# A change to a kernel

A Trainium2 kernel in raw Bass. Each change is traced through the code before it is run; then its result is given, and at the end why.

## The inputs

The reference program's inputs, by name, type and shape:

~~~text
x: float32 [128, 128, 256]
adj: float32 [128, 128]
L0_gnn_w_qkv: float32 [256, 768]
L0_gnn_w_proj: float32 [256, 256]
L0_gnn_b_proj: float32 [256]
L0_gnn_ln_gamma: float32 [256]
L0_gnn_ln_beta: float32 [256]
L1_gnn_Wq: float32 [256, 256]
L1_gnn_Wk: float32 [256, 256]
L1_gnn_Wv: float32 [256, 256]
L2_gnn_W: float32 [256, 256]
L2_gnn_a: float32 [512, 1]
L2_gnn_beta: float32 [1]
L3_gnn_weight: float32 [256, 256]
L3_gnn_bias: float32 [256]
~~~

## The kernel

This version passes the check below. Parts that the changes do not touch are left out, as marked.

~~~python
import numpy as np
import concourse.bass as bass
from concourse import mybir
from contextlib import ExitStack
def gnn_stack(nc, x, adj, adj_t, w_qkv, w_proj, b_proj, gamma, beta_ln, w_q, w_k, w_v_t,
              w_gat, a_gat, beta_gat, w_out, b_out, out):
    f32 = mybir.dt.float32
    f32r = mybir.dt.float32r
    bf16 = mybir.dt.bfloat16
    ALU = mybir.AluOpType
    ACT = mybir.ActivationFunctionType
    AX = mybir.AxisListType
    B, N, D = x.shape
    H = 8
    HD = D // H
    C = D // 128
    PAIRS = B // 2
    RG = 128 // HD
    HC = H // RG
    W33 = HD + 1
    SCALE = float(HD) ** -0.5
    EPS = 1e-5
    MASKED = -1e30
    STREAMS = 6
# ... lines 25 to 27 left out
    with ctx:
        def sb(name, shape, dt=f32):
            return ctx.enter_context(nc.sbuf_tensor(name, shape, dt))
        def sem(name):
            return ctx.enter_context(nc.semaphore(name))
# ... lines 33 to 42 left out
        w_out_sb = sb("w_out_sb", [128, C, D])
        w_qk_sb = sb("w_qk_sb", [128, C, D])
        w_qkv_p = parts("w_qkv", [128, C, 3 * D])
        w_proj_p = parts("w_proj", [128, C, D])
        w_v_p = parts("w_v", [128, C, D])
        w_gat_p = parts("w_gat", [128, C, D])
        w_out_p = parts("w_out", [128, C, D])
        w_qk_p = parts("w_qk", [128, C, D])
        a_gat_bc = sb("a_gat_bc", [128, 2, D])
        b_proj_bc = sb("b_proj_bc", [128, D])
        gamma_bc = sb("gamma_bc", [128, D])
# ... lines 54 to 59 stand in the diff
        ones = sb("ones", [128, 1])
        minus_half = sb("minus_half", [128, 2])
        eps = sb("eps", [128, 2])
        turn = sb("turn", [1, 1])
        x0 = sb("x0", [128, 2, 2, D])
# ... lines 65 to 71 stand in the diff
        LN_O = 4
        stats = sb("stats", [128, NORMS, 2, 6])
        mean_var = sb("mean_var", [128, NORMS, 2, 2])
        var_eps = sb("var_eps", [128, NORMS, 2])
        rstd = sb("rstd", [128, NORMS, 2])
        shift3 = sb("shift3", [128, 2])
# ... lines 78 to 84 stand in the diff
        neg_max = sb("neg_max", [128, BC, RG])
        probs = sb("probs", [128, BC, RG, N])
        probs_t = sb("probs_t", [128, BC, RG, N])
        inv_sum = sb("inv_sum", [128, 2, H])
        o_heads = sb("o_heads", [128, 2, D])
        o_t = parts("o_t", [128, 2, C, N])
# ... lines 91 to 93 left out
        g_t = sb("g_t", [128, C, 2 * N])
        v1 = sb("v1", [128, 2, D])
        rel = sb("rel", [128, 2, N])
        rel_sq = sb("rel_sq", [128, 2, N])
# ... lines 98 to 104 stand in the diff
        e_leaky = sb("e_leaky", [128, 2, N])
        e_mask = sb("e_mask", [128, 2, N])
        e_neg_max = sb("e_neg_max", [128, 2])
# ... lines 108 to 118 stand in the diff
        bank4 = ctx.enter_context(nc.psum_tensor("bank4", [128, 512], f32))
        bank5 = ctx.enter_context(nc.psum_tensor("bank5", [128, 512], f32))
        bank6 = ctx.enter_context(nc.psum_tensor("bank6", [128, 512], f32))
        bank7 = ctx.enter_context(nc.psum_tensor("bank7", [128, 512], f32))
        const_in = sem("const_in")
        x_in = [sem(f"x_in{i}") for i in range(2)]
# ... lines 125 to 130 stand in the diff
        ln_eps = [sem(f"ln_eps{k}") for k in range(NORMS)]
        ln_rstd = [sem(f"ln_rstd{k}") for k in range(NORMS)]
        z_ready = [sem(f"z_ready{k}") for k in range(3)]
        h_t_psum = [sem(f"h_t_psum{k}") for k in range(3)]
        h_hi_ready = [sem(f"h_hi_ready{k}") for k in range(3)]
        h_lo_ready = [sem(f"h_lo_ready{k}") for k in range(3)]
        xb_ready, h1_full_ready = sem("xb_ready"), sem("h1_full_ready")
        q_psum, k_psum, v0_psum = sem("q_psum"), sem("k_psum"), sem("v0_psum")
        q_ready, k_ready, v0_ready = sem("q_ready"), sem("k_ready"), sem("v0_ready")
        scores_psum, max_ready = sem("scores_psum"), sem("max_ready")
        probs_ready, probs_t_psum, probs_t_ready = sem("probs_ready"), sem("probs_t_psum"), sem("probs_t_ready")
        heads_psum, inv_sum_ready, o_heads_ready = sem("heads_psum"), sem("inv_sum_ready"), sem("o_heads_ready")
        o_t_psum, o_hi_ready, o_lo_ready = sem("o_t_psum"), sem("o_hi_ready"), sem("o_lo_ready")
        o_psum, o_ready = sem("o_psum"), sem("o_ready")
        o_res_ready, o_gam_ready, x1_ready = sem("o_res_ready"), sem("o_gam_ready"), sem("x1_ready")
        g_psum, g_ready, v1_psum, v1_ready = sem("g_psum"), sem("g_ready"), sem("v1_psum"), sem("v1_ready")
# ... lines 147 to 161 stand in the diff
        block = ctx.enter_context(nc.Block())
        def done(p, n=1):
            return (p + 1) * n
        def wait_before(eng, s, p, n=1):
            if not isinstance(p, int) or p > 0:
                eng.wait_ge(s, p * n)
# ... lines 168 to 177 left out
        def both(row):
            return row[:].unsqueeze(1).to_broadcast([128, 2, row.shape[-1]])
# ... lines 180 to 200 left out
        def _(sp):
# ... lines 202 to 205 left out
            def step(t, par, load, store):
                p1, p5 = t - 1, t - 5
                peeled = isinstance(t, int)
                if load:
                    sp.wait_ge(z_ready[0], done(p1))
                    sp.wait_ge(xb_ready, done(p1))
                    sp.dma_start(x0[:, 1 - par], x_pairs[p1 + 2] if peeled else x_pairs[bass.ds(p1 + 2, 1)][0])\
                      .then_inc(x_in[1 - par], 16)
                if store:
                    sp.wait_ge(x4_ready, done(p5))
                    sp.dma_start(out_pairs[p5] if peeled else out_pairs[bass.ds(p5, 1)][0],
                                 x4[:, 1 - par]).then_inc(x_out[1 - par], 16)
# ... lines 218 to 227 left out
        def _(pe):
            def product(dst, lhs_t, rhs, pick_l, pick_r):
                terms = [(c, a, b) for c in range(C) for a, b in ((0, 0), (0, 1), (1, 0))]
                for n, (c, a, b) in enumerate(terms):
                    last = pe.matmul(dst, pick_l(lhs_t[a], c), pick_r(rhs[b], c),
                                     start=n == 0, stop=n == len(terms) - 1)
                return last
            def transposes(dst, src, k):
                for b in range(2):
                    for c in range(C):
                        last = pe.transpose(dst[:, (c * 2 + b) * N:(c * 2 + b + 1) * N],
                                            src[:, b, c * 128:(c + 1) * 128], ident[:])
                last.then_inc(h_t_psum[k], 1)
            def rows(dst, h, w, w0, signal):
                for b in range(2):
                    last = product(dst[:, b * D:(b + 1) * D], h, w,
                                   lambda a, c: a[:, c, b * N:(b + 1) * N], lambda a, c: a[:, c, w0:w0 + D])
                last.then_inc(signal, 1)
# ... lines 246 to 256 left out
            pe.wait_ge(ident_made, 2)
# ... lines 258 to 260 left out
            def step(t, par, on):
                p0, p1, p2, p3, p4, p5 = [t - s for s in range(STREAMS)]
                entry, front, middle, relation, gat, last_layer = on
                peeled = isinstance(t, int)
                on_before = streams(t - 1) if peeled else on
                def transpose_probs(s):
                    pe.wait_ge(probs_ready, done(p2, BC) - (BC - 1 - s))
                    for r in range(RG):
                        last = pe.transpose(mid[:, s, r * N:(r + 1) * N], probs[:, s, r], ident[:])
                    last.then_inc(probs_t_psum, 1)
                def scores(b):
                    for hc in range(HC):
# ... lines 273 to 279 stand in the diff
                    pe.wait_ge(probs_t_ready, done(p2, BC) - HC * (1 - b))
                    for h in range(H):
                        last = pe.matmul(mid[:, b, h * W33:(h + 1) * W33], probs_t[:, b * HC + h // RG, h % RG],
                                         v0[:, par, b, h], start=True, stop=True)
                    last.then_inc(heads_psum, 1)
# ... lines 285 to 299 stand in the diff
                    if on_before[3]:
                        wait_before(pe, x2_ready, p3, 2)
# ... lines 302 to 314 stand in the diff
                if last_layer:
                    pe.wait_ge(h3_ready, done(p5))
                    if on_before[0]:
                        pe.wait_ge(h_lo_ready[0], done(p1))
                    elif on_before[3]:
                        wait_before(pe, v1_ready, p3)
                    else:
                        wait_before(pe, x4_ready, p5)
                    for c in range(C):
                        for b in range(2):
                            last = pe.matmul(bank7[:, (c * 2 + b) * N:(c * 2 + b + 1) * N],
                                             h3[:, b, c * 128:(c + 1) * 128], adj_t_sb[:], start=True, stop=True)
# ... lines 327 to 355 stand in the diff
                    last.then_inc(s2_psum, 1)
                if relation:
                    pe.wait_ge(h_hi_ready[1], done(p3))
                    pe.wait_ge(h_lo_ready[1], done(p3))
                    columns(bank5, w_qk_p, 0, h_t[1], g_psum)
                if middle:
                    transpose_probs(3)
                if relation:
                    if last_layer:
                        pe.wait_ge(x4_ready, done(p5))
                    elif entry or on_before[0]:
                        pe.wait_ge(h_lo_ready[0], done(p1))
                    rows(bank7, h_t[1], w_v_p, 0, v1_psum)
                if relation:
                    pe.wait_ge(g_ready, done(p3))
                    for b in range(2):
                        for c in range(C):
# ... lines 373 to 392 stand in the diff
                    elif on_before[3]:
                        wait_before(pe, x2_ready, p3, 2)
                    pe.wait_ge(v1_ready, done(p3))
                    pe.wait_ge(rel_ready, done(p3))
# ... lines 397 to 413 stand in the diff
                        pe.wait_ge(v1_ready, done(p3))
# ... lines 415 to 420 stand in the diff
            act.wait_ge(const_in, ALL_CONSTS)
            for w, (hi, _) in SPLIT[:-1]:
                act.activation(hi[:], w[:], ACT.Copy).then_inc(w_hi_ready, 1)
            act.wait_ge(folded, 1)
            act.activation(w_qk_sb[:], bank4[:], ACT.Copy).then_inc(folded_ready, 1)
            act.activation(w_qk_p[0][:], bank4[:], ACT.Copy).then_inc(w_hi_ready, 1)
            def step(t, par, on):
                p0, p1, p2, p3, p4, p5 = [t - s for s in range(STREAMS)]
                entry, front, middle, relation, gat, last_layer = on
                def relu_hi(k, p, bank, users):
                    act.wait_ge(h_t_psum[k], done(p))
                    for psum in users:
                        wait_before(act, psum, p)
                    act.activation(h_t[k][0][:], bank[:], ACT.Relu).then_inc(h_hi_ready[k], 1)
                def exps(s):
                    if s % 2 == 0:
                        act.wait_ge(max_ready, done(p2, 2) - (1 - s // 2))
                    wait_before(act, probs_t_psum, p2, BC)
                    for r in range(RG):
                        last = act.activation(probs[:, s, r], mid[:, s, r * N:(r + 1) * N], ACT.Exp,
                                              bias=neg_max[:, s, r:r + 1])
                    last.then_inc(probs_ready, 1)
                def copy_probs_t(s):
# ... lines 444 to 485 stand in the diff
                    act.wait_ge(s2_psum, done(p4))
                    for b in range(2):
                        act.activation(e_sum[:, b], bank4[:, 256 + b * N:256 + (b + 1) * N], ACT.Identity,
                                       bias=s_sb[:, b, 0:1]).then_inc(e_sum_ready, 1)
                if front:
                    act.wait_ge(k_psum, done(p1))
                    for r in range(RG):
                        at = slice(r * HD, (r + 1) * HD)
# ... lines 494 to 505 stand in the diff
                if middle:
                    copy_probs_t(3)
                if relation:
                    act.wait_ge(v1_psum, done(p3))
                    act.activation(v1[:], bank7[:], ACT.Copy).then_inc(v1_ready, 1)
# ... lines 511 to 536 stand in the diff
                    dve.wait_ge(folded_ready, 1)
                dve.tensor_tensor(lo[:], w[:], hi[:].bitcast(f32), ALU.subtract).then_inc(w_lo_ready, 1)
            def moments(k, p, src):
                wait_before(dve, ln_rstd[k], p)
                for b in range(2):
                    dve.bn_stats(stats[:, k, b], src[:, b]).then_inc(ln_stats[k], 1)
                dve.wait_ge(ln_stats[k], done(p, 2))
                dve.memset(turn[:], 0.0)
                for b in range(2):
                    dve.bn_aggr(mean_var[:, k, b], stats[:, k, b]).then_inc(ln_moments[k], 1)
            def normalize(k, p, dst, src, signal):
                dve.wait_ge(ln_rstd[k], done(p))
                for b in range(2):
                    last = dve.tensor_scalar(dst[:, b], src[:, b], mean_var[:, k, b, 0:1], rstd[:, k, b:b + 1],
                                             ALU.subtract, ALU.mult)
                last.then_inc(signal, 1)
            def relu_lo(k, p, bank):
                dve.wait_ge(h_hi_ready[k], done(p))
                dve.scalar_tensor_tensor(h_t[k][1][:].rearrange("p c n -> p (c n)"), bank[:], 0.0,
                                         h_t[k][0][:].rearrange("p c n -> p (c n)").bitcast(f32),
                                         ALU.max, ALU.subtract).then_inc(h_lo_ready[k], 1)
            def step(t, par, on):
                p0, p1, p2, p3, p4, p5 = [t - s for s in range(STREAMS)]
                entry, front, middle, relation, gat, last_layer = on
                def maxima(half):
                    dve.wait_ge(scores_psum, done(p2, 2) - (1 - half))
                    if half == 0:
                        wait_before(dve, probs_ready, p2, BC)
# ... lines 565 to 570 stand in the diff
                    dve.wait_ge(o_psum, done(p3))
# ... lines 572 to 588 stand in the diff
                    dve.wait_ge(o_res_ready, done(p3))
                    for b in range(2):
                        dve.scalar_tensor_tensor(x1[:, 1 - par, b], o_gam[:, b], rstd[:, LN_O, b:b + 1], o_res[:, b],
                                                 ALU.mult, ALU.add).then_inc(x1_ready, 1)
                if gat:
                    relu_lo(2, p4, bank4)
                if relation:
                    dve.wait_ge(x1_ready, done(p3, 2))
                    moments(1, p3, x1[:, 1 - par])
                if last_layer:
                    dve.wait_ge(y_hi_ready, done(p5))
                    dve.tensor_tensor(y_t[1][:].rearrange("p c n -> p (c n)"), bank7[:],
                                      y_t[0][:].rearrange("p c n -> p (c n)").bitcast(f32), ALU.subtract)\
                       .then_inc(y_lo_ready, 1)
# ... lines 603 to 608 stand in the diff
                    for b in range(2):
                        for j in range(2):
                            dve.tensor_tensor_reduce(out=s_prod[:, b, j], in0=hw[:, b], in1=a_gat_bc[:, j],
                                                     scale=1.0, scalar=0.0, op0=ALU.mult, op1=ALU.add,
                                                     accum_out=s_sb[:, b, j:j + 1]).then_inc(s_ready, 1)
                if last_layer:
                    dve.wait_ge(y_psum, done(p5))
                    dve.wait_ge(x3b_ready, done(p5))
                    if not isinstance(t, int) or p5 > 1:
                        dve.wait_ge(x_out[1 - par], 8 * (p5 - (1 - par)))
                    dve.tensor_tensor(x4[:, 1 - par], bank7[:].rearrange("p (b d) -> p b d", b=2), x3b[:], ALU.add)\
                       .then_inc(x4_ready, 1)
                if entry:
                    dve.wait_ge(x_in[par], 8 * (p0 - par + 2))
                    moments(0, p0, x0[:, par])
                if gat:
                    dve.wait_ge(e_sum_ready, done(p4, 2))
                    dve.scalar_tensor_tensor(e_leaky[:], e_sum[:], 0.2, e_sum[:], ALU.mult, ALU.max)\
                       .then_inc(e_leaky_ready, 1)
                if entry:
                    wait_before(dve, h_t_psum[0], p0)
                    normalize(0, p0, z[0], x0[:, par], z_ready[0])
                if gat:
                    dve.wait_ge(e_mask_ready, done(p4))
# ... lines 633 to 701 stand in the diff
            for m in (ident, ident_b):
                pool.memset(m[:], 0.0).then_inc(idents_zeroed, 1)
            pool.memset(ones[:], 1.0).then_inc(fills_made, 1)
            pool.memset(minus_half[:], -0.5).then_inc(fills_made, 1)
            pool.memset(eps[:], EPS).then_inc(fills_made, 1)
            pool.memset(v0[:, :, :, :, HD:W33], 1.0).then_inc(fills_made, 1)
            pool.memset(k_diag[:], 0.0).then_inc(fills_made, 1)
            pool.wait_ge(idents_zeroed, 2)
            for m in (ident, ident_b):
                pool.affine_select(out=m[:], in_=m[:], compare_op=ALU.not_equal, fill=1.0, base=0,
# ... lines 712 to 717 stand in the diff
                pool.wait_ge(ln_eps[k], done(p))
                pool.tensor_tensor(rstd[:, k], var_eps[:, k], minus_half[:], ALU.pow).then_inc(ln_rstd[k], 1)
            def step(t, par, on):
                p0, p1, p2, p3, p4, p5 = [t - s for s in range(STREAMS)]
                entry, front, middle, relation, gat, last_layer = on
                if relation:
# ... lines 724 to 726 left out
                    pool.tensor_tensor(o_res[:], o[:], xb[:, 1 - par], ALU.add).then_inc(o_res_ready, 1)
                if relation:
                    inverse_root(LN_O, p3, done(p3, 2))
                if front:
                    pool.wait_ge(x_in[1 - par], 8 * (p1 - (1 - par) + 2))
                    if relation:
                        pool.wait_ge(o_res_ready, done(p3))
                    pool.tensor_tensor(xb[:, 1 - par], x0[:, 1 - par], both(beta_ln_bc), ALU.add).then_inc(xb_ready, 1)
                if relation:
                    wait_before(pool, z_ready[1], p3)
                    inverse_root(1, p3, done(p3, 2))
# ... lines 738 to 744 stand in the diff
                    pool.tensor_tensor(h_t[1][1][:], h_t1_full[:], h_t[1][0][:].bitcast(f32), ALU.subtract)\
                        .then_inc(h_lo_ready[1], 1)
                if entry:
                    wait_before(pool, z_ready[0], p0)
                    inverse_root(0, p0, done(p0, 2))
                if gat:
                    pool.wait_ge(e_leaky_ready, done(p4))
                    pool.tensor_tensor(e_mask[:], e_leaky[:], both(adj_sb), ALU.mult).then_inc(e_mask_ready, 1)
                if relation:
                    pool.wait_ge(rel_ready, done(p3))
                    wait_before(pool, sum_sq_psum, p3)
                    pool.tensor_tensor(rel_sq[:], rel[:], rel[:], ALU.mult).then_inc(rel_sq_ready, 1)
                    pool.wait_ge(sum_sq_ready, done(p3))
                    wait_before(pool, x2_ready, p3, 2)
                    pool.tensor_tensor(inv_norm[:], sum_sq[:], minus_half[:], ALU.pow).then_inc(inv_norm_ready, 1)
                if gat:
                    wait_before(pool, h3_ready, p4)
                    inverse_root(3, p4, done(p4, 2))
                if relation:
                    wait_before(pool, z_ready[2], p3)
# ... lines 765 to 799 left out
~~~

## The check

Each version is built for the chip and then run in the instruction-level simulator with its race detector on. The run must end, and the outputs must be finite and agree with the reference within bounds. A version can fail by a data race, a semaphore race, a deadlock, NaN or inf, wrong values, a read of memory that it has not written, or a refusal by the build. The simulator fills memory that was never written with NaN and refuses most reads of bytes that still belong to an earlier tile. The race detector takes semaphore waits and drains, with what follows from them, as order. Queue order serves between TensorE's matmuls and transposes, except in the row-tile case below; on another engine it does not order a compute instruction's write after an earlier compute instruction's read, whatever the distance. It also counts as data races, when nothing orders them, two engines on one PSUM bank and 32-partition quadrant, reads included; two matmuls from different row tiles of one tiling mode into one bank and quadrant; and two Pool instructions in which different Q7 cores both read or both write the same 16 partitions, the cores being counted from each operand's start partition. A wait on an engine's compute instruction covers its earlier compute instructions. Most reads of SBUF or PSUM bytes last written under another tensor's name are refused, padding included.

## Change 1, to the kernel above

~~~diff
--- before.py
+++ after.py
@@ -54,6 +54,8 @@
         beta_ln_bc = sb("beta_ln_bc", [128, D])
         b_out_bc = sb("b_out_bc", [128, D])
         beta_gat_bc = sb("beta_gat_bc", [128, 1])
+        beta_ident = sb("beta_ident", [128, 128])
+        b_out_less = sb("b_out_less", [128, D])
         ident = sb("ident", [128, 128])
         ident_b = sb("ident_b", [128, 128], bf16)
         mask_b = sb("mask_b", [128, N], bf16)
@@ -65,7 +67,7 @@
         xb = sb("xb", [128, 2, 2, D])
         x1 = sb("x1", [128, 2, 2, D])
         x2 = sb("x2", [128, 2, 2, D])
-        x3 = sb("x3", [128, 2, 2, D])
+        x3_up = sb("x3_up", [128, 2, 2, D])
         x3b = sb("x3b", [128, 2, D])
         x4 = sb("x4", [128, 2, 2, D])
         NORMS = 5
@@ -78,7 +80,7 @@
         z = [sb(f"z{k}", [128, 2, D]) for k in range(3)]
         h_t = [parts(f"h_t{k}", [128, C, 2 * N]) for k in range(3)]
         h_t1_full = sb("h_t1_full", [128, C, 2 * N])
-        q_t = sb("q_t", [128, HC, 2 * N])
+        q_t = sb("q_t", [128, 2, HC, 2 * N])
         k_diag = sb("k_diag", [128, HC, RG, 2 * N])
         v0 = sb("v0", [128, 2, 2, H, W33])
         BC = 2 * HC
@@ -98,7 +100,6 @@
         sum_sq = sb("sum_sq", [128, 2])
         inv_norm = sb("inv_norm", [128, 2])
         hw = sb("hw", [128, 2, D])
-        hw_beta = sb("hw_beta", [128, 2, D])
         s_prod = sb("s_prod", [128, 2, 2, D])
         s_sb = sb("s_sb", [128, 2, 2])
         e_sum = sb("e_sum", [128, 2, N])
@@ -108,11 +109,10 @@
         att = sb("att", [128, 2, N])
         att_sum = sb("att_sum", [128, 2])
         att_inv = sb("att_inv", [128, 2])
+        att_norm = sb("att_norm", [128, 2, N])
         att_t = sb("att_t", [128, 2, N])
-        u = sb("u", [128, 2, D])
-        u_neg = sb("u_neg", [128, 2, D])
         u_exp = sb("u_exp", [128, 2, D])
-        x2_neg = sb("x2_neg", [128, 2, D])
+        x2_exp = sb("x2_exp", [128, 2, D])
         h3 = sb("h3", [128, 2, D])
         y_t = parts("y_t", [128, C, 2 * N])
         mid = ctx.enter_context(nc.psum_tensor("mid", [128, BC, 512], f32))
@@ -125,6 +125,7 @@
         x_out = [sem(f"x_out{i}") for i in range(2)]
         idents_zeroed, ident_made, fills_made = sem("idents_zeroed"), sem("ident_made"), sem("fills_made")
         mask_made, folded, folded_ready = sem("mask_made"), sem("folded"), sem("folded_ready")
+        gat_consts_made = sem("gat_consts_made")
         w_hi_ready, w_lo_ready = sem("w_hi_ready"), sem("w_lo_ready")
         ln_stats = [sem(f"ln_stats{k}") for k in range(NORMS)]
         ln_moments = [sem(f"ln_moments{k}") for k in range(NORMS)]
@@ -147,15 +148,13 @@
         rel_psum, rel_ready, rel_sq_ready = sem("rel_psum"), sem("rel_ready"), sem("rel_sq_ready")
         sum_sq_psum, sum_sq_ready, inv_norm_ready = sem("sum_sq_psum"), sem("sum_sq_ready"), sem("inv_norm_ready")
         rel_v_psum, x2_ready = sem("rel_v_psum"), sem("x2_ready")
-        hw_psum, hw_ready, hw_beta_ready, s_ready = (
-            sem("hw_psum"), sem("hw_ready"), sem("hw_beta_ready"), sem("s_ready"))
+        hw_psum, hw_ready, s_ready = sem("hw_psum"), sem("hw_ready"), sem("s_ready")
         s2_psum, e_sum_ready, e_leaky_ready, e_mask_ready, e_max_ready = (
             sem("s2_psum"), sem("e_sum_ready"), sem("e_leaky_ready"), sem("e_mask_ready"), sem("e_max_ready"))
-        att_ready, att_inv_ready, att_t_psum, att_t_ready = (
-            sem("att_ready"), sem("att_inv_ready"), sem("att_t_psum"), sem("att_t_ready"))
-        att_h_psum, u_ready, u_neg_ready, u_exp_ready, x2_neg_ready, x3_ready, x3b_ready = (
-            sem("att_h_psum"), sem("u_ready"), sem("u_neg_ready"), sem("u_exp_ready"),
-            sem("x2_neg_ready"), sem("x3_ready"), sem("x3b_ready"))
+        att_ready, att_inv_ready, att_norm_ready, att_t_psum, att_t_ready = (
+            sem("att_ready"), sem("att_inv_ready"), sem("att_norm_ready"), sem("att_t_psum"), sem("att_t_ready"))
+        u_psum, u_exp_ready, x2_exp_ready, x3_ready, x3b_ready = (
+            sem("u_psum"), sem("u_exp_ready"), sem("x2_exp_ready"), sem("x3_ready"), sem("x3b_ready"))
         shift3_ready, h3_ready, y_t_psum, y_hi_ready, y_lo_ready, y_psum, x4_ready = (
             sem("shift3_ready"), sem("h3_ready"), sem("y_t_psum"), sem("y_hi_ready"), sem("y_lo_ready"),
             sem("y_psum"), sem("x4_ready"))
@@ -273,7 +272,7 @@
                         s = b * HC + hc
                         pe.matmul(mid[:, s], ident_b[:], mask_b[:].unsqueeze(1).to_broadcast([128, RG, N]),
                                   start=True, stop=False)
-                        last = pe.matmul(mid[:, s], q_t[:, hc, b * N:(b + 1) * N],
+                        last = pe.matmul(mid[:, s], q_t[:, par, hc, b * N:(b + 1) * N],
                                          k_diag[:, hc, :, b * N:(b + 1) * N], start=False, stop=True)
                     last.then_inc(scores_psum, 1)
                 def heads_times_values(b):
@@ -285,15 +284,8 @@
                 if middle:
                     pe.wait_ge(q_ready, done(p2))
                     pe.wait_ge(k_ready, done(p2))
-                    wait_before(pe, o_heads_ready, p2)
+                    wait_before(pe, o_heads_ready, p2, 2)
                     scores(0)
-                if relation:
-                    pe.wait_ge(o_hi_ready, done(p3))
-                    pe.wait_ge(o_lo_ready, done(p3))
-                    for b in range(2):
-                        last = product(mid[:, 3, b * D:(b + 1) * D], o_t, w_proj_p,
-                                       lambda a, c: a[:, b, c], lambda a, c: a[:, c])
-                    last.then_inc(o_psum, 1)
                 if front:
                     pe.wait_ge(h_hi_ready[0], done(p1))
                     pe.wait_ge(h_lo_ready[0], done(p1))
@@ -302,13 +294,23 @@
                     elif on_before[1]:
                         wait_before(pe, k_ready, p1)
                     columns(bank6, w_qkv_p, 0, h_t[0], q_psum)
+                if relation:
+                    pe.wait_ge(o_hi_ready, done(p3))
+                    pe.wait_ge(o_lo_ready, done(p3))
+                    for b in range(2):
+                        last = product(mid[:, 3, b * D:(b + 1) * D], o_t, w_proj_p,
+                                       lambda a, c: a[:, b, c], lambda a, c: a[:, c])
+                    last.then_inc(o_psum, 1)
+                if front:
+                    pe.wait_ge(q_ready, done(p1))
+                    rows(bank6, h_t[0], w_qkv_p, 2 * D, v0_psum)
                 if middle:
                     wait_before(pe, o_lo_ready, p2)
                     wait_before(pe, o_ready, p2)
                     scores(1)
                 if gat:
                     pe.wait_ge(z_ready[2], done(p4))
-                    wait_before(pe, u_ready, p4)
+                    wait_before(pe, x3_ready, p4)
                     transposes(bank4, z[2], 2)
                 if middle:
                     transpose_probs(0)
@@ -327,29 +329,26 @@
                     last.then_inc(y_t_psum, 1)
                 if middle:
                     transpose_probs(1)
-                if front:
-                    pe.wait_ge(q_ready, done(p1))
-                    rows(bank6, h_t[0], w_qkv_p, 2 * D, v0_psum)
                 if gat:
                     pe.wait_ge(h_hi_ready[2], done(p4))
                     pe.wait_ge(h_lo_ready[2], done(p4))
                     rows(bank4, h_t[2], w_gat_p, 0, hw_psum)
-                if relation:
-                    pe.wait_ge(z_ready[1], done(p3))
-                    wait_before(pe, sum_sq_ready, p3)
-                    transposes(bank5, z[1], 1)
                 if last_layer:
                     pe.wait_ge(y_hi_ready, done(p5))
                     pe.wait_ge(y_lo_ready, done(p5))
                     rows(bank7, y_t, w_out_p, 0, y_psum)
-                if middle:
-                    transpose_probs(2)
+                if relation:
+                    pe.wait_ge(z_ready[1], done(p3))
+                    wait_before(pe, sum_sq_ready, p3)
+                    transposes(bank5, z[1], 1)
                 if front:
                     pe.wait_ge(v0_ready, done(p1))
                     columns(bank6, w_qkv_p, D, h_t[0], k_psum)
+                if middle:
+                    transpose_probs(2)
                 if gat:
                     pe.wait_ge(s_ready, done(p4, 4))
-                    pe.wait_ge(hw_beta_ready, done(p4))
+                    pe.wait_ge(hw_ready, done(p4))
                     for b in range(2):
                         last = pe.transpose(bank4[:, 256 + b * N:256 + (b + 1) * N],
                                             s_sb[:, b, 1:2].to_broadcast([128, 128]), ident[:])
@@ -373,20 +372,13 @@
                             last = pe.matmul(bank5[:, b * N:(b + 1) * N], h_t1_full[:, c, b * N:(b + 1) * N],
                                              g_t[:, c, b * N:(b + 1) * N], start=c == 0, stop=c == C - 1)
                     last.then_inc(rel_psum, 1)
-                if gat:
-                    pe.wait_ge(att_ready, done(p4, 2))
-                    for b in range(2):
-                        last = pe.transpose(bank4[:, b * N:(b + 1) * N], att[:, b], ident[:])
+                if middle:
+                    heads_times_values(0)
+                if gat:
+                    pe.wait_ge(att_norm_ready, done(p4, 2))
+                    for b in range(2):
+                        last = pe.transpose(bank4[:, b * N:(b + 1) * N], att_norm[:, b], ident[:])
                     last.then_inc(att_t_psum, 1)
-                if middle:
-                    heads_times_values(0)
-                if gat:
-                    pe.wait_ge(att_t_ready, done(p4))
-                    for b in range(2):
-                        last = pe.matmul(bank4[:, b * D:(b + 1) * D], att_t[:, b], hw[:, b], start=True, stop=True)
-                    last.then_inc(att_h_psum, 1)
-                if middle:
-                    heads_times_values(1)
                 if relation:
                     if front:
                         pe.wait_ge(k_ready, done(p1))
@@ -397,17 +389,6 @@
                     for b in range(2):
                         last = pe.matmul(bank6[:, b * D:(b + 1) * D], rel[:, b], v1[:, b], start=True, stop=True)
                     last.then_inc(rel_v_psum, 1)
-                    pe.wait_ge(rel_sq_ready, done(p3))
-                    for b in range(2):
-                        last = pe.matmul(bank5[:, 256 + b:257 + b], rel_sq[:, b], ones[:], start=True, stop=True)
-                    last.then_inc(sum_sq_psum, 1)
-                if middle:
-                    pe.wait_ge(o_heads_ready, done(p2))
-                    for b in range(2):
-                        for c in range(C):
-                            last = pe.transpose(mid[:, 2, (b * C + c) * N:(b * C + c + 1) * N],
-                                                o_heads[:, b, c * 128:(c + 1) * 128], ident[:])
-                    last.then_inc(o_t_psum, 1)
                 if entry:
                     pe.wait_ge(z_ready[0], done(p0))
                     if relation:
@@ -415,6 +396,25 @@
                     elif on_before[0]:
                         wait_before(pe, h_lo_ready[0], p0)
                     transposes(bank7, z[0], 0)
+                if gat:
+                    pe.wait_ge(att_t_ready, done(p4))
+                    for b in range(2):
+                        last = pe.matmul(bank4[:, b * D:(b + 1) * D], att_t[:, b], hw[:, b], start=True, stop=True)
+                    last.then_inc(u_psum, 1)
+                if relation:
+                    pe.wait_ge(rel_sq_ready, done(p3))
+                    for b in range(2):
+                        last = pe.matmul(bank5[:, 256 + b:257 + b], rel_sq[:, b], ones[:], start=True, stop=True)
+                    last.then_inc(sum_sq_psum, 1)
+                if middle:
+                    heads_times_values(1)
+                if middle:
+                    for b in range(2):
+                        pe.wait_ge(o_heads_ready, done(p2, 2) - (1 - b))
+                        for c in range(C):
+                            last = pe.transpose(mid[:, 2, (b * C + c) * N:(b * C + c + 1) * N],
+                                                o_heads[:, b, c * 128:(c + 1) * 128], ident[:])
+                    last.then_inc(o_t_psum, 1)
             run(pe, step)
         @block.scalar
         def _(act):
@@ -444,42 +444,43 @@
                     act.wait_ge(probs_t_psum, done(p2, BC) - (BC - 1 - s))
                     wait_before(act, heads_psum, p2, 2)
                     act.activation(probs_t[:, s], mid[:, s], ACT.Copy).then_inc(probs_t_ready, 1)
-                if middle:
-                    exps(0)
-                if middle:
-                    exps(1)
                 if front:
                     act.wait_ge(q_psum, done(p1))
-                    if middle:
-                        act.wait_ge(scores_psum, done(p2, 2))
-                    act.activation(q_t[:], bank6[:], ACT.Copy, scale=SCALE).then_inc(q_ready, 1)
+                    act.activation(q_t[:, 1 - par], bank6[:], ACT.Copy, scale=SCALE).then_inc(q_ready, 1)
+                if middle:
+                    exps(0)
+                if last_layer:
+                    act.wait_ge(shift3_ready, done(p5))
+                    wait_before(act, y_t_psum, p5)
+                    for b in range(2):
+                        last = act.activation(h3[:, b], x3_up[:, 1 - par, b], ACT.Relu, bias=shift3[:, b:b + 1],
+                                              scale=rstd[:, 3, b:b + 1])
+                    last.then_inc(h3_ready, 1)
+                if front:
+                    act.wait_ge(v0_psum, done(p1))
+                    act.activation(v0[:, 1 - par, :, :, 0:HD], bank6[:].rearrange("p (b h d) -> p b h d", b=2, h=H),
+                                   ACT.Copy).then_inc(v0_ready, 1)
                 if gat:
                     relu_hi(2, p4, bank4, [hw_psum])
                 if middle:
-                    copy_probs_t(0)
-                if middle:
-                    exps(2)
+                    exps(1)
                 if last_layer:
                     act.wait_ge(y_t_psum, done(p5))
                     wait_before(act, y_psum, p5)
                     act.activation(y_t[0][:], bank7[:], ACT.Copy).then_inc(y_hi_ready, 1)
                 if middle:
+                    copy_probs_t(0)
+                if middle:
                     copy_probs_t(1)
-                if middle:
-                    exps(3)
-                if front:
-                    act.wait_ge(v0_psum, done(p1))
-                    act.activation(v0[:, 1 - par, :, :, 0:HD], bank6[:].rearrange("p (b h d) -> p b h d", b=2, h=H),
-                                   ACT.Copy).then_inc(v0_ready, 1)
                 if gat:
                     act.wait_ge(hw_psum, done(p4))
                     act.activation(hw[:], bank4[:], ACT.Copy).then_inc(hw_ready, 1)
-                if gat:
-                    act.activation(hw_beta[:], bank4[:], ACT.Identity, scale=beta_gat_bc[:]).then_inc(hw_beta_ready, 1)
                 if relation:
                     relu_hi(1, p3, bank5, [v1_psum])
                     wait_before(act, rel_psum, p3)
                     act.activation(h_t1_full[:], bank5[:], ACT.Relu).then_inc(h1_full_ready, 1)
+                if middle:
+                    exps(2)
                 if middle:
                     copy_probs_t(2)
                 if gat:
@@ -494,12 +495,14 @@
                         last = act.activation(k_diag[at, :, r, :], bank6[at, :].rearrange("p (h n) -> p h n", h=HC),
                                               ACT.Copy)
                     last.then_inc(k_ready, 1)
+                if middle:
+                    exps(3)
                 if relation:
                     act.wait_ge(g_psum, done(p3))
                     act.activation(g_t[:], bank5[:], ACT.Copy).then_inc(g_ready, 1)
                 if gat:
                     act.wait_ge(e_max_ready, done(p4))
-                    wait_before(act, att_inv_ready, p4)
+                    wait_before(act, att_norm_ready, p4, 2)
                     for b in range(2):
                         act.activation(att[:, b], e_mask[:, b], ACT.Exp, bias=e_neg_max[:, b:b + 1],
                                        accum_out=att_sum[:, b:b + 1]).then_inc(att_ready, 1)
@@ -511,26 +514,24 @@
                 if gat:
                     act.wait_ge(att_t_psum, done(p4))
                     act.activation(att_t[:], bank4[:, 0:2 * N], ACT.Copy).then_inc(att_t_ready, 1)
-                if gat:
-                    act.wait_ge(u_neg_ready, done(p4))
-                    act.activation(u_exp[:], u_neg[:], ACT.Exp).then_inc(u_exp_ready, 1)
+                if entry:
+                    relu_hi(0, p0, bank7, [k_psum])
+                if gat:
+                    act.wait_ge(u_psum, done(p4))
+                    wait_before(act, x2_exp_ready, p4)
+                    act.activation(u_exp[:].rearrange("p b d -> p (b d)"), bank4[:], ACT.Exp).then_inc(u_exp_ready, 1)
                 if middle:
                     act.wait_ge(o_t_psum, done(p2))
                     act.activation(o_t[0][:], mid[:, 2], ACT.Copy).then_inc(o_hi_ready, 1)
-                if entry:
-                    relu_hi(0, p0, bank7, [k_psum])
-                if gat:
-                    act.wait_ge(shift3_ready, done(p4))
-                    wait_before(act, y_t_psum, p4)
-                    for b in range(2):
-                        last = act.activation(h3[:, b], x3[:, par, b], ACT.Relu, bias=shift3[:, b:b + 1],
-                                              scale=rstd[:, 3, b:b + 1])
-                    last.then_inc(h3_ready, 1)
             run(act, step)
         @block.vector
         def _(dve):
             dve.wait_ge(const_in, ALL_CONSTS)
             dve.tensor_scalar(mask_b[:], adj_sb[:], 0.0, MASKED, ALU.is_equal, ALU.mult).then_inc(mask_made, 1)
+            dve.wait_ge(ident_made, 2)
+            dve.tensor_scalar(beta_ident[:], ident[:], beta_gat_bc[:], None, ALU.mult).then_inc(gat_consts_made, 1)
+            dve.tensor_scalar(b_out_less[:], b_out_bc[:], -1.0, None, ALU.add).then_inc(gat_consts_made, 1)
+            dve.wait_ge(gat_consts_made, 2)
             for n, (w, (hi, lo)) in enumerate(SPLIT):
                 dve.wait_ge(w_hi_ready, n + 1)
                 if w is w_qk_sb:
@@ -565,6 +566,15 @@
                     at = slice(2 * half, 2 * half + 2)
                     dve.tensor_reduce(neg_max[:, at], mid[:, at].rearrange("p s (r m) -> p s r m", m=N),
                                       op=ALU.max, axis=AX.X, negate=True).then_inc(max_ready, 1)
+                def divide_heads(b):
+                    heads = mid[:, b, 0:H * W33].rearrange("p (h d) -> p h d", h=H)
+                    dve.wait_ge(heads_psum, done(p2, 2) - (1 - b))
+                    dve.reciprocal(inv_sum[:, b], heads[:, :, HD]).then_inc(inv_sum_ready, 1)
+                    dve.wait_ge(inv_sum_ready, done(p2, 2) - (1 - b))
+                    wait_before(dve, o_t_psum, p2)
+                    dve.tensor_tensor(o_heads[:, b].rearrange("p (h d) -> p h d", h=H), heads[:, :, 0:HD],
+                                      inv_sum[:, b].unsqueeze(2).to_broadcast([128, H, HD]), ALU.mult)\
+                       .then_inc(o_heads_ready, 1)
                 if middle:
                     maxima(0)
                 if relation:
@@ -572,17 +582,23 @@
                     wait_before(dve, o_res_ready, p3)
                     dve.tensor_tensor(o[:], mid[:, 3].rearrange("p (b d) -> p b d", b=2), both(b_proj_bc), ALU.add)\
                        .then_inc(o_ready, 1)
+                if last_layer:
+                    dve.wait_ge(ln_rstd[3], done(p5))
+                    wait_before(dve, h3_ready, p5)
+                    dve.scalar_tensor_tensor(shift3[:], mean_var[:, 3, :, 0], -1.0, rstd[:, 3], ALU.mult, ALU.mult)\
+                       .then_inc(shift3_ready, 1)
                 if relation:
                     dve.wait_ge(o_ready, done(p3))
                     moments(LN_O, p3, o)
+                if relation:
+                    wait_before(dve, h_t_psum[2], p3)
+                    normalize(2, p3, z[2], x2[:, 1 - par], z_ready[2])
                 if relation:
                     dve.wait_ge(ln_moments[LN_O], done(p3, 2))
                     for b in range(2):
                         last = dve.scalar_tensor_tensor(o_gam[:, b], o[:, b], mean_var[:, LN_O, b, 0:1], gamma_bc[:],
                                                         ALU.subtract, ALU.mult)
                     last.then_inc(o_gam_ready, 1)
-                if middle:
-                    maxima(1)
                 if relation:
                     dve.wait_ge(o_gam_ready, done(p3))
                     dve.wait_ge(ln_rstd[LN_O], done(p3))
@@ -603,6 +619,8 @@
                 if relation:
                     wait_before(dve, h_t_psum[1], p3)
                     normalize(1, p3, z[1], x1[:, 1 - par], z_ready[1])
+                if middle:
+                    maxima(1)
                 if gat:
                     dve.wait_ge(hw_ready, done(p4))
                     wait_before(dve, s2_psum, p4)
@@ -633,69 +651,53 @@
                     wait_before(dve, att_ready, p4, 2)
                     dve.tensor_reduce(e_neg_max[:], e_mask[:], op=ALU.max, axis=AX.X, negate=True)\
                        .then_inc(e_max_ready, 1)
+                if gat:
                     dve.wait_ge(att_ready, done(p4, 2))
                     dve.reciprocal(att_inv[:], att_sum[:]).then_inc(att_inv_ready, 1)
+                    dve.wait_ge(att_inv_ready, done(p4))
+                    wait_before(dve, att_t_psum, p4)
+                    for b in range(2):
+                        dve.scalar_tensor_tensor(att_norm[:, b], att[:, b], att_inv[:, b:b + 1], beta_ident[:],
+                                                 ALU.mult, ALU.add).then_inc(att_norm_ready, 1)
                 if relation:
                     dve.wait_ge(rel_psum, done(p3))
                     wait_before(dve, rel_v_psum, p3)
                     dve.tensor_tensor(rel[:], bank5[:, 0:2 * N].rearrange("p (b n) -> p b n", b=2),
                                       both(adj_sb), ALU.mult).then_inc(rel_ready, 1)
-                if gat:
-                    dve.wait_ge(att_h_psum, done(p4))
-                    dve.wait_ge(att_inv_ready, done(p4))
-                    dve.wait_ge(hw_beta_ready, done(p4))
-                    for b in range(2):
-                        last = dve.scalar_tensor_tensor(u[:, b], bank4[:, b * D:(b + 1) * D], att_inv[:, b:b + 1],
-                                                        hw_beta[:, b], ALU.mult, ALU.add)
-                    last.then_inc(u_ready, 1)
-                    dve.wait_ge(u_ready, done(p4))
-                    dve.tensor_scalar(u_neg[:], u[:], 0.0, None, ALU.min).then_inc(u_neg_ready, 1)
-                if middle:
-                    heads = mid[:, 0:2, 0:H * W33].rearrange("p b (h d) -> p b h d", h=H)
-                    dve.wait_ge(heads_psum, done(p2, 2))
-                    dve.reciprocal(inv_sum[:], heads[:, :, :, HD]).then_inc(inv_sum_ready, 1)
-                    dve.wait_ge(inv_sum_ready, done(p2))
-                    wait_before(dve, o_t_psum, p2)
-                    dve.tensor_tensor(o_heads[:].rearrange("p b (h d) -> p b h d", h=H), heads[:, :, :, 0:HD],
-                                      inv_sum[:].unsqueeze(3).to_broadcast([128, 2, H, HD]), ALU.mult)\
-                       .then_inc(o_heads_ready, 1)
-                if gat:
-                    dve.wait_ge(u_exp_ready, done(p4))
-                    dve.scalar_tensor_tensor(x2_neg[:], u_exp[:], -1.0, x2[:, par], ALU.add, ALU.add)\
-                       .then_inc(x2_neg_ready, 1)
-                    dve.wait_ge(x2_neg_ready, done(p4))
-                    dve.scalar_tensor_tensor(x3[:, par], u[:], 0.0, x2_neg[:], ALU.max, ALU.add).then_inc(x3_ready, 1)
+                if middle:
+                    divide_heads(0)
+                if entry:
+                    relu_lo(0, p0, bank7)
                 if relation:
                     dve.wait_ge(sum_sq_psum, done(p3))
                     dve.tensor_copy(sum_sq[:], bank5[:, 256:258]).then_inc(sum_sq_ready, 1)
                 if gat:
-                    dve.wait_ge(x3_ready, done(p4))
-                    moments(3, p4, x3[:, par])
+                    dve.wait_ge(u_exp_ready, done(p4))
+                    dve.scalar_tensor_tensor(x2_exp[:], u_exp[:], 1.0, x2[:, par], ALU.min, ALU.add)\
+                       .then_inc(x2_exp_ready, 1)
+                    dve.wait_ge(x2_exp_ready, done(p4))
+                    dve.scalar_tensor_tensor(x3_up[:, par], bank4[:].rearrange("p (b d) -> p b d", b=2), 0.0, x2_exp[:],
+                                             ALU.max, ALU.add).then_inc(x3_ready, 1)
+                if middle:
+                    divide_heads(1)
+                if relation:
+                    dve.wait_ge(rel_v_psum, done(p3))
+                    dve.wait_ge(inv_norm_ready, done(p3))
+                    for b in range(2):
+                        dve.scalar_tensor_tensor(x2[:, 1 - par, b], bank6[:, b * D:(b + 1) * D], inv_norm[:, b:b + 1],
+                                                 x1[:, 1 - par, b], ALU.mult, ALU.add).then_inc(x2_ready, 1)
                 if middle:
                     dve.wait_ge(o_hi_ready, done(p2))
                     wait_before(dve, o_psum, p2)
                     dve.tensor_tensor(o_t[1][:].rearrange("p b c n -> p (b c n)"), mid[:, 2],
                                       o_t[0][:].rearrange("p b c n -> p (b c n)").bitcast(f32), ALU.subtract)\
                        .then_inc(o_lo_ready, 1)
-                if relation:
-                    dve.wait_ge(rel_v_psum, done(p3))
-                    dve.wait_ge(inv_norm_ready, done(p3))
-                    for b in range(2):
-                        dve.scalar_tensor_tensor(x2[:, 1 - par, b], bank6[:, b * D:(b + 1) * D], inv_norm[:, b:b + 1],
-                                                 x1[:, 1 - par, b], ALU.mult, ALU.add).then_inc(x2_ready, 1)
+                if gat:
+                    dve.wait_ge(x3_ready, done(p4))
+                    moments(3, p4, x3_up[:, par])
                 if relation:
                     dve.wait_ge(x2_ready, done(p3, 2))
                     moments(2, p3, x2[:, 1 - par])
-                if entry:
-                    relu_lo(0, p0, bank7)
-                if gat:
-                    dve.wait_ge(ln_rstd[3], done(p4))
-                    wait_before(dve, h3_ready, p4)
-                    dve.scalar_tensor_tensor(shift3[:], mean_var[:, 3, :, 0], -1.0, rstd[:, 3], ALU.mult, ALU.mult)\
-                       .then_inc(shift3_ready, 1)
-                if relation:
-                    wait_before(dve, h_t_psum[2], p3)
-                    normalize(2, p3, z[2], x2[:, 1 - par], z_ready[2])
             run(dve, step)
         @block.gpsimd
         def _(pool):
@@ -712,6 +714,7 @@
                                    pattern=[[-1, 128]], channel_multiplier=1).then_inc(ident_made, 1)
             pool.wait_ge(const_in, ALL_CONSTS)
             pool.wait_ge(fills_made, 5)
+            pool.wait_ge(gat_consts_made, 2)
             def inverse_root(k, p, moments_done):
                 pool.wait_ge(ln_moments[k], moments_done)
                 pool.tensor_tensor(var_eps[:, k], mean_var[:, k, :, 1], eps[:], ALU.add).then_inc(ln_eps[k], 1)
@@ -738,7 +741,7 @@
                 if last_layer:
                     pool.wait_ge(x3_ready, done(p5))
                     wait_before(pool, x4_ready, p5)
-                    pool.tensor_tensor(x3b[:], x3[:, 1 - par], both(b_out_bc), ALU.add).then_inc(x3b_ready, 1)
+                    pool.tensor_tensor(x3b[:], x3_up[:, 1 - par], both(b_out_less), ALU.add).then_inc(x3b_ready, 1)
                 if relation:
                     pool.wait_ge(h1_full_ready, done(p3))
                     wait_before(pool, v1_psum, p3)
~~~

### Trace

1. The diff, hunk by hunk.
- Constants: `beta_ident` and `b_out_less` added.
- `x3` renamed `x3_up`. `q_t` gains a leading dimension of 2. `hw_beta`, `u`, `u_neg` go; `att_norm` comes; `x2_neg` becomes `x2_exp`.
- Semaphores: `gat_consts_made`, `att_norm_ready`, `u_psum`, `x2_exp_ready` come; `hw_beta_ready`, `att_h_psum`, `u_ready`, `u_neg_ready`, `x2_neg_ready` go.
- PE: `q_t` indexed by `par`; `o_heads_ready` counted by 2; the o projection (mid bank 3), the v0 rows (bank6), `transposes(bank5...)`, `transpose_probs(2)`, the attention matmuls (bank4), `sum_sq`, `heads_times_values` and the o_t transposes move.
- ACT: `q_t[:, 1 - par]`, the exps, h3 (now stream p5), v0, `relu_hi(0)`; `u_exp` reads bank4 directly.
- DVE: two setup constants; `divide_heads` per b; `shift3` moves to `last_layer` with p5; `normalize(2, ...)` moves to the front part of the step; `maxima(1)`, `att_norm`, `x2_exp`, `x3_up`, `moments(3)`, `relu_lo(0)` move.
- Pool: waits `gat_consts_made`; `x3b` uses `x3_up` and `b_out_less`.

2. Shapes and space. `o_heads[:, b, c * 128:...]`, the four-bank `mid`, and `bank7` of 512 columns holding `(c * 2 + b) * N` fit N=128, D=256, C=2, HD=32, RG=4, HC=2, BC=4. Added per partition: 512 for `beta_ident`, 1024 for `b_out_less`, 2048 for `q_t`, 1024 for `att_norm`, in all 4608 bytes. Removed: 2048 + 4096 = 6144. The total shrinks by 1536 bytes.

3. Setup. Can `ident_made` and `gat_consts_made` wait on each other? Pool runs both `affine_select` calls before `pool.wait_ge(gat_consts_made, 2)`. DVE waits `ident_made` 2 and then increments `gat_consts_made` twice. The two constants read `ident`, `beta_gat_bc` and `b_out_bc`, covered by `ident_made` and `const_in`. No cycle. Pool's wait also orders `b_out_less` before `x3b`.

4. Algebra. ELU is max(u,0) + min(exp(u),1) - 1. `x2_exp` is min(exp u,1)+x2 and `x3_up` adds max(u,0), so `x3_up` is x3+1. The norm is unchanged by that shift, and `x3b` adds b_out-1. `att_norm` is att·inv + beta·I; its transpose times `hw` is att·hw + beta·hw. The values agree. An overflowing exp would need u beyond about 88; the min would return 1, though an inf would exist on the way.

5. `q_t`. In step t ACT writes `q_t[:, 1 - par]` for p1, while PE reads `q_t[:, par]` for p2. The half being written was last read by the scores of step t-1. `act.wait_ge(q_psum, done(p1))` is on a PE increment issued after them, and a wait on an instruction covers its earlier ones. Closed.

6. Mid banks. Bank 3: the o projection overwrites the probs_t left by the previous step. `heads_times_values(1)` waited `probs_t_ready` at done(p2, 4) in that step, so the ACT copies are finished. `scores(1)` then waits `o_ready` at p2, which equals done(p3), so the DVE read is done. Bank 2: `scores(1)` waits `o_lo_ready` at p2. Banks 0 and 1: `o_heads_ready` at 2·p2 is both halves of the previous stream. `divide_heads(0)` reads bank 0 while PE writes bank 1. All closed.

7. Bank6. PE writes q, waits `q_ready`, writes v0, waits `v0_ready`, writes k. ACT does q, v0, k in that order. Closed. In the first steps, with only entry, front or middle on, ACT's `exps(0)` and `exps(1)` wait on `scores_psum` through `max_ready` from `maxima(0)`. PE issues `scores(0)` without needing anything later. `maxima(1)` precedes `exps(2)`. No cycle for t = 0, 1, 2.

8. `shift3`. It now sits in `if last_layer` and waits `ln_rstd[3]` at done(p5). `moments(3, p4, x3_up[:, par])` ran at the end of the previous step, where p4 had today's p5 value. The old parity `par` is today's `1 - par`, and ACT's h3 reads `x3_up[:, 1 - par]`. Producer one step before consumer: closed.

9. `normalize(2)`. Was the stream index shifted in the same way? The new lines, between `moments(LN_O, p3, o)` and the `o_gam` block, are `if relation:` / `wait_before(dve, h_t_psum[2], p3)` / `normalize(2, p3, z[2], x2[:, 1 - par], z_ready[2])`. The guard is still relation and the stream still p3, with x2's half still `1 - par`.

10. First trip with relation on: stream 0 has p3 = 0, at t = 3. The `wait_before` for p3 = 0 emits nothing. `normalize` begins with `dve.wait_ge(ln_rstd[2], done(0))`, which is `ln_rstd[2] >= 1`. The incrementer is Pool: `inverse_root(k, ...)` does `pool.wait_ge(ln_moments[k], moments_done)` before its `pow` and `.then_inc(ln_rstd[k], 1)`. `ln_moments[2]` is incremented only in `moments(2, p3, x2[:, 1 - par])`, the last block of the same DVE step. No earlier step runs it, since relation was off for t = 0, 1, 2. DVE therefore waits for work queued behind its own wait.

11. Could the call of `inverse_root(2, ...)`, partly left out, help? At t = 3 Pool meets `inverse_root(1, p3, done(p3, 2))` first. It needs `ln_moments[1] >= 2`, from DVE's `moments(1, p3, ...)`, also queued after the blocked normalize. Pool stops there, so the left-out line is never reached. x2 of stream 0 is unmade too: it needs `rel_v_psum` and `inv_norm_ready`, both downstream of x1, which DVE writes after the block.

12. The rest of t = 3: PE's `transposes(bank5, z[1], 1)` waits `z_ready[1]`, which never comes. ACT then stops in `relu_hi(1, ...)`. SP waits `z_ready[0]`, `xb_ready` and `x4_ready`. No engine can free DVE. The wait precedes any loop-carried effect, so it holds on every schedule.

13. Remaining places. `att_norm` waits `att_t_psum` at p4 before overwriting and `att_ready` at done(p4, 2) before reading. `x3_up` reads bank4 only after `u_exp_ready`, which follows ACT's read of it, and the next `transposes(bank4...)` waits `x3_ready`. These close. They run first at t = 4, beyond the stall.

14. Weighing. Nothing found in setup or in steps 0 to 2 fails. The cycle of steps 9 to 11 is certain in the first relation step: the moved normalize kept p3 where its producer still runs at the end of the same step. The forecast is a deadlock, DVE waiting for `ln_rstd[2] >= 1`.

Verdict before the run: it deadlocks (chance of passing: 2 in 100).

### Result

The version deadlocked.

~~~text
DeadlockException: Deadlock detected!
simulate(): machine quiescent with 49 timeline(s) still parked — deadlock:
  core 0 I-2002: parked on SemWait { wait: SyncWait { sync_type: semaphore, id: 138, ant_name: Some("h_t_psum1"), wait_mode: sem_ge_imm, wait_value: Some(1), wait_reg: None }, receive_overhead_ns: 8 }
  core 0 I-2699: parked on SemWait { wait: SyncWait { sync_type: semaphore, id: 131, ant_name: Some("ln_rstd2"), wait_mode: sem_ge_imm, wait_value: Some(1), wait_reg: None }, receive_overhead_ns: 7 }
  core 0 I-3704: parked on SemWait { wait: SyncWait { sync_type: semaphore, id: 120, ant_name: Some("ln_moments1"), wait_mode: sem_ge_imm, wait_value: Some(2), wait_reg: None }, receive_overhead_ns: 35 }
[cut]
~~~

## Trying a fix

Steps 9 to 11 found it: `ln_rstd2`, wait_value 1, on I-2699 is DVE's moved `normalize(2, p3, ...)`; `ln_moments1`, wait_value 2, on I-3704 is Pool's. The repair advances guard, stream and half together: `gat`, `p4`, `par`. `shift3` already did so. The message is cut.

~~~diff
--- before.py
+++ after.py
@@ -591,7 +591,7 @@
                     dve.wait_ge(o_ready, done(p3))
                     moments(LN_O, p3, o)
-                if relation:
-                    wait_before(dve, h_t_psum[2], p3)
-                    normalize(2, p3, z[2], x2[:, 1 - par], z_ready[2])
+                if gat:
+                    wait_before(dve, h_t_psum[2], p4)
+                    normalize(2, p4, z[2], x2[:, par], z_ready[2])
                 if relation:
                     dve.wait_ge(ln_moments[LN_O], done(p3, 2))
~~~

At t = 3 the block is now off; at t = 4 it finds the statistics of stream 0 from the previous step and precedes PE's `transposes(bank4, z[2], 2)`. The wait on `h_t_psum[2]` frees `z[2]`, and `ln_stats[2]` orders the later overwrite of `mean_var`. No space or count changes. Pool's last `z_ready[2]` wait at p3 is met by this normalize. The remaining risk is a fault in the reordered banks at t = 4 or later, which the stall hid. Chance of passing: 88 in 100.

The patched version passed the check.

The run confirms that moving guard, stream and half together ends the deadlock, and no later fault showed in the simulator; the patched version was not run on a chip. The patch cures the fault and adds no order beyond what the new place needs. It gives up no part of the change: the block keeps its early place. The other moved blocks passed only together with it, so none is proven alone. The try says that `shift3` already advanced the half, but that block names none: it advanced guard and stream, and the half moved in its reader, ACT's h3. The try also rests on a left-out Pool line, the `inverse_root(2, ...)` that raises `ln_rstd[2]` one step before the moved normalize; the pass bears it out.

## Why change 1 failed

The rule is in the code: an engine waits in its program order for an increment that depends on its own later work. In the kernel above, the same `p3` block was safe because it stood at the end of the step, after `moments(2, ...)`. The Trainium skill's page Debugging Trainium Hangs lists an unsatisfiable set of semaphore waits as a cause of hangs, so a chip would hang too (not run).

The trace in hindsight. The forecast was right, by the true cause. Step 10 decided it, and step 11 rightly put Pool's stop at `ln_moments[1]`.

One side remark is false. Step 12, under "The rest of t = 3", says "SP waits `z_ready[0]`, `xb_ready` and `x4_ready`". At t = 3 the load needs `z_ready[0]` and `xb_ready` at 3, both reached: the first by the end of t = 2, the second by Pool before `inverse_root(1, ...)`. A store at t = 3 would have p5 = -2, so `x4_ready` is not yet in question. SP lacks `z_ready[0]` at 4 only in step 4. Step 4 of the trace has a slip as well: its product "att·hw + beta·hw" leaves out inv. It is att·inv·hw + beta·hw, so the values still agree.

Step 11 touched left-out Pool lines but did not rest on them. The pass of the patched version supports the checks closed in steps 2 to 8 and 13 in the simulator only.

To carry over. When a block moves earlier in a software-pipelined step, follow what it waits for back through every engine. If that chain reaches work that now stands after the block on its own engine, the wait cannot be met. The block can stay behind that work, as in the kernel above, or that work can move ahead of the block too, or, where the step before can supply it, the block can take the next older stream, with guard, stream index and buffer parity moved on together.
